# A change to a kernel

A Trainium2 kernel in raw Bass. Each change is traced through the code before it is run; then its result is given, and at the end why.

## The inputs

The reference program's inputs, by name, type and shape:

~~~text
x: float32 [1250, 1024]
src: int32 [20000]
dst: int32 [20000]
L0_gnn_W: float32 [4, 1024, 256]
L0_gnn_a_l: float32 [4, 256]
L0_gnn_a_r: float32 [4, 256]
L0_ffn_rail_maker: float32 [4, 64, 16, 16]
L0_ffn_rail_up_proj: float32 [4, 64, 64, 16]
L0_ffn_w_cproj: float32 [1024, 16384]
L1_gnn_W: float32 [1024, 1024]
L1_gnn_b: float32 [1024]
L1_ffn_w1s: float32 [1024, 256]
L1_ffn_w2s: float32 [1024, 256]
L1_ffn_w3s: float32 [256, 1024]
L1_ffn_W1: float32 [8, 1024, 256]
L1_ffn_W2: float32 [8, 1024, 256]
L1_ffn_W3: float32 [8, 256, 1024]
L1_ffn_Wg: float32 [1024, 8]
~~~

## The kernel

This version passes the check below. Parts that the changes do not touch are left out, as marked.

~~~python
from contextlib import ExitStack
import concourse.bass as bass
from concourse import mybir
F32 = mybir.dt.float32
F32R = mybir.dt.float32r
F16 = mybir.dt.float16
I32 = mybir.dt.int32
U16 = mybir.dt.uint16
ALU = mybir.AluOpType
ACT = mybir.ActivationFunctionType
AX = mybir.AxisListType
NODES = 1250
DIM = 1024
EDGES = 20000
HEADS = 4
P = 125
TILES = NODES // P
CHUNKS = EDGES // P
GROUP = 6
GROUPS = (CHUNKS + GROUP - 1) // GROUP
HALF_C = CHUNKS // 2
HEAD_F = DIM // HEADS
KT = DIM // 128
BANK = 512
RAILS = 64
# ... lines 26 to 28 left out
EXPERTS = 8
INTER = 256
SLOT = 128
SLOTS = (NODES - EXPERTS) // SLOT + EXPERTS
EXTRAS = SLOTS - EXPERTS
SLOPE = 0.2
EPS = 1e-5
FAR = -1e30
# ... lines 37 to 39 left out
XN_UP = 256.0
# ... lines 41 to 45 left out
LARGE = 2048
PICKS = 16
# ... lines 48 to 53 stand in the diff
        self.nc, self.ctx, self.stage = nc, ctx, stage
    def sb(self, name, shape, dt):
        return self.ctx.enter_context(self.nc.sbuf_tensor(f"{self.stage}_{name}", shape, dt))
    def ps(self, name, shape):
        return self.ctx.enter_context(self.nc.psum_tensor(f"{self.stage}_{name}", shape, F32))
    def sem(self, name):
        semaphore = self.nc.alloc_semaphore(f"{self.stage}_{name}")
        self.spent.append(semaphore)
        return semaphore
def recycle(nc):
    nc.clear_and_free_semaphores(list(Core.spent))
    Core.spent.clear()
    nc.all_engine_barrier()
def row_stats(nc, stat_parts, X, t):
    for half in range(2):
        st = nc.vector.bn_stats(stat_parts[:, t, half, :], X[:, t, half * BANK:(half + 1) * BANK])
    return st
SPLIT = (("hi", "hi"), ("hi", "lo"), ("lo", "hi"))
# ... lines 72 to 78 stand in the diff
    with ExitStack() as ctx:
        c = Core(nc, ctx, "open")
        src_f, dst_f = [c.sb(n, [P, 2 * CHUNKS + GROUP], F32) for n in ("src_f", "dst_f")]
# ... lines 82 to 92 stand in the diff
        reach, meets, ups = [short[0][:, k] for k in range(3)]
        downs, up_to, down_to = [short[1][:, k] for k in range(3)]
        begin, before = c.sb("begin", [TILES, 1], F32), c.sb("before", [TILES, TILES], F32)
        low, low1, high = c.sb("low", [TILES, 1], F32), c.sb("low1", [TILES, 1], F32), c.sb("high", [TILES, 1], F32)
# ... lines 97 to 117 stand in the diff
        own, own_low = [early[:, 2 * CHUNKS + k * 8 * RAIL_W:2 * CHUNKS + (k + 1) * 8 * RAIL_W].rearrange("p (r i) -> p r i", r=8)
# ... lines 119 to 123 left out
        lent = room[:, 0:2 * (4096 + 4096 + 512 + 2048)].bitcast(F32)
# ... lines 125 to 132 left out
        ps_z = c.ps("ps_z", [P, 2, BANK])
        iotas, own_set, side_set, ident_zero, ident_set = [c.sem(n) for n in ("iotas", "own_set", "side_set", "ident_zero", "ident_set")]
        edges_in, weights_in, rows_in = c.sem("edges_in"), c.sem("weights_in"), c.sem("rows_in")
# ... lines 136 to 145 left out
        x_turned, z_sum, z_set = c.sem("x_turned"), c.sem("z_sum"), c.sem("z_set")
        z_stored, dots_set = c.sem("z_stored"), c.sem("dots_set")
        deg_set = c.sem("deg_set")
        w_summed, w_tops_set, w_step = c.sem("w_summed"), c.sem("w_tops_set"), c.sem("w_step")
        w_hi_set, w_lo_set, xt_hi_set, xt_lo_set = c.sem("w_hi_set"), c.sem("w_lo_set"), c.sem("xt_hi_set"), c.sem("xt_lo_set")
# ... lines 151 to 158 left out
        with nc.Block() as block:
            @block.sync
            def _(sp):
                def x_load(t):
                    rows_to(sp, X[:, t, :], x[t * P:(t + 1) * P, :], x_in[t])
                sp.dma_start(src_i, src).then_inc(edges_in, 16)
                sp.dma_start(dst_i, dst).then_inc(edges_in, 16)
                sp.dma_start(mk_c, maker.rearrange("(o r) j h i -> (r j) o (h i)", r=8)).then_inc(weights_in, 16)
                sp.dma_start(up_c, up.rearrange("(o r) j h k -> (r j) o (h k)", r=8)).then_inc(weights_in, 16)
                x_load(0)
                x_load(1)
# ... lines 170 to 187 stand in the diff
            def _(pool):
                nc.gpsimd.memset(ident[:], 0.0).then_inc(ident_zero, 1)
                pool.wait_ge(ident_zero, 1)
                nc.gpsimd.affine_select(out=ident[:], in_=ident[:], compare_op=ALU.not_equal, fill=1.0, base=0,
# ... lines 192 to 194 left out
                nc.gpsimd.iota(fill_i, [[GROUP, GROUPS]], base=0, channel_multiplier=0).then_inc(iotas, 1)
                nc.gpsimd.iota(begin_i[:], [[0, 1]], base=0, channel_multiplier=P).then_inc(iotas, 1)
                nc.gpsimd.iota(before_i[:], [[1, TILES]], base=0, channel_multiplier=-1).then_inc(iotas, 1)
                nc.gpsimd.iota(iota_i[:], [[1, NODES]], base=0, channel_multiplier=0).then_inc(iotas, 1)
# ... lines 199 to 219 left out
            def _(dve):
# ... lines 221 to 278 left out
                def spread(n, lo, hi):
                    dve.wait_ge(std_set, n + 1)
                    nc.vector.reciprocal(rstd[:, lo:hi], std[:, lo:hi]).then_inc(rstd_set, 1)
                    dve.wait_ge(rstd_set, n + 1)
# ... lines 283 to 318 left out
                    nc.vector.scalar_tensor_tensor(combs["lo"][:].rearrange("p o h f -> p (o h f)"),
                                                   comb.rearrange("p o f -> p (o f)"), up_scale[:, 0:1].bitcast(F32),
                                                   combs["hi"][:].rearrange("p o h f -> p (o h f)"), ALU.mult,
                                                   ALU.subtract).then_inc(lo_set, 1)
                def w_scales():
# ... lines 324 to 329 left out
                    nc.vector.tensor_scalar(z_down[:], w_two[:].bitcast(F32), 2.0 ** -Z_UP / XN_UP, None, ALU.mult).then_inc(w_step, 1)
                    dve.wait_ge(w_step, 4)
                def w_lo(k):
                    dve.wait_ge(w_hi_set, k + 1)
                    nc.vector.scalar_tensor_tensor(wz_of[k]["lo"], wz[:, k, :], w_up[:, 0:1].bitcast(F32), wz_of[k]["hi"],
                                                   ALU.mult, ALU.subtract).then_inc(w_lo_set, 1)
                def x_lo(n):
                    for h in range(2):
                        dve.wait_ge(xt_hi_set, 2 * n + h + 1)
                        nc.vector.tensor_tensor(xt_of[n % 2]["lo"][:, 4 * h:4 * h + 4, :],
                                                ps_t[:, h, :].rearrange("p (k f) -> p k f", f=128)[:, :, 0:P],
# ... lines 341 to 351 stand in the diff
                                                                 1.0, 0.0, ALU.mult, ALU.add, to[:, t, h:h + 1])
                    dot.then_inc(dots_set, 1)
# ... lines 354 to 356 left out
                spread(0, 0, 2)
# ... lines 358 to 397 left out
            def _(pe):
# ... lines 399 to 418 left out
                def half_z(t, half):
                    pe.wait_ge(xt_lo_set, 2 * t + 2)
# ... lines 421 to 428 stand in the diff
                    pe.wait_ge(xt_lo_set, 2)
                    for k in range(KT):
                        if k == 5:
                            turn(1)
# ... lines 433 to 440 stand in the diff
                def turn_counts(t):
                    pe.wait_ge(f_ready, t + 1)
                    if t + 1 < TILES:
                        pe.wait_ge(xt_lo_set, 2 * t + 4)
                    for j in range(TILES):
                        mm = nc.tensor.transpose(ps_t[0:P, j // 4, (j % 4) * P:(j % 4 + 1) * P],
                                                 count_f[:, j * P:(j + 1) * P], ident[0:P, 0:P])
                    mm.then_inc(turned, 1)
                pe.sem_inc(hot_used, GROUP)
# ... lines 450 to 496 left out
            def _(act):
                def root(n, lo, hi):
                    act.wait_ge(stat_set, 2 * n + 2)
                    nc.scalar.activation(std[:, lo:hi], mean_var[:, lo:hi, 1], ACT.Sqrt, bias=eps_down[:],
                                         scale=XN_UP ** -2).then_inc(std_set, 1)
                def w_sum(k):
# ... lines 503 to 505 left out
                    nc.scalar.activation(w_junk[k % 2], wz[:, k, :], ACT.Abs, accum_out=w_sums[:, k:k + 1]).then_inc(w_summed, 1)
                def w_hi(k):
                    if k >= 2:
                        act.wait_ge(w_lo_set, k - 1)
                    nc.scalar.activation(wz_of[k]["hi"], wz[:, k, :], ACT.Copy, scale=w_up[:, 0:1].bitcast(F32)).then_inc(w_hi_set, 1)
                def x_hi(n):
# ... lines 512 to 517 stand in the diff
                def z_copy(t, half):
                    act.wait_ge(z_sum, 2 * t + half + 1)
# ... lines 520 to 526 stand in the diff
                    for j in range(TILES):
                        cp = nc.scalar.activation(ct[:, j, t * P:(t + 1) * P], ps_t[0:P, j // 4, (j % 4) * P:(j % 4 + 1) * P],
                                                  ACT.Copy, accum_out=deg_part[:, t, j:j + 1])
                    cp.then_inc(tu_ready, 1)
# ... lines 531 to 535 left out
                for b in range(2):
                    up_of = nc.scalar.activation(upb[:, :, b, :], up_c.rearrange("p o (h k) -> p (o h) k", h=HEADS), ACT.Copy,
                                                 scale=side[:, b:b + 1])
# ... lines 539 to 545 left out
                for t in range(TILES):
# ... lines 547 to 574 left out
                    if t == 0:
                        z_copy(t, 1)
                    count_turned(t)
                    if t >= 1:
                        z_copy(t, 1)
                    if t == 1:
# ... lines 581 to 587 stand in the diff
    DEEP = 4
    TAKE_LAG = 3
# ... lines 590 to 597 stand in the diff
        col_a, col_b = [cols[:, :, k].rearrange("p h t -> p t h") for k in range(2)]
        lines, last_lines = c.sb("lines", [2 * (HEADS - 2) * TILES, P], F32), c.sb("last_lines", [2 * TILES, P], F32)
        lines_turned, lines_set, lines_out = c.sem("lines_turned"), c.sem("lines_set"), c.sem("lines_out")
        last_turned, last_set, last_out = c.sem("last_turned"), c.sem("last_set"), c.sem("last_out")
        warm, first_cells = c.sb("warm", [P, 1], F32), c.sb("first_cells", [P, HALF], F32)
        rows_in = [c.sem(f"rows_in{h}") for h in range(HEADS)]
# ... lines 604 to 606 left out
        z_in = [c.sem(f"z_in{k}") for k in range(HEADS)]
        edgeless, maxed, cols_set = c.sem("edgeless"), c.sem("maxed"), c.sem("cols_set")
        rows_turned, rows_set, far_set = c.sem("rows_turned"), c.sem("rows_set"), c.sem("far_set")
        ones_set, root_set, dis_set = c.sem("ones_set"), c.sem("root_set"), c.sem("dis_set")
# ... lines 611 to 616 stand in the diff
        LATE_COLS, LATE_LINES = SWITCH - 6, SWITCH - 4
        ps_line, ps_last = ps[0:2 * (HEADS - 2) * TILES, 6, :], ps[0:2 * TILES, 2, :]
        maxima = [(t, t, 0) for t in range(TILES)] + [(TILES + t, t, h) for t in range(TILES) for h in range(1, LAST)]
        maxima += [(2 * TILES + t, t, LAST) for t in range(TILES)]
        EARLY = LAST * TILES
# ... lines 622 to 627 left out
            return EARLY + j - 2 * TILES + 1
# ... lines 629 to 644 stand in the diff
            dve.wait_ge(cols_set, done + 1)
            nc.vector.scalar_tensor_tensor(peak[at], top[at], SLOPE, top[at], ALU.mult, ALU.max).then_inc(cols_set, 1)
            dve.wait_ge(cols_set, done + 2)
            nc.vector.tensor_tensor(col_a[at], er[at], peak[at], ALU.subtract).then_inc(cols_set, 1)
            nc.vector.scalar_tensor_tensor(col_b[at], er[at], SLOPE, peak[at], ALU.mult, ALU.subtract).then_inc(cols_set, 1)
# ... lines 650 to 669 stand in the diff
                dve.wait_ge(dis_set, 1)
            @block.scalar
            def _(act):
# ... lines 673 to 692 stand in the diff
                def spread(n, col, h):
                    if n >= 2:
                        pe.wait_ge(rows_set, n - 1)
                    for t in range(TILES):
# ... lines 697 to 710 stand in the diff
        def low(m):
            return pieces[m >= LOW_SWITCH][m % 2]
        def arg(m):
            return pieces[m >= SWITCH][2 + m % 2]
# ... lines 715 to 721 left out
        xn = [spare[1][0:P, k * DIM:(k + 1) * DIM] for k in range(2)]
# ... lines 723 to 728 left out
        with nc.Block() as block:
            @block.sync
            def _(sp):
                sp.wait_ge(lines_set, 1)
                sp.dma_start(rows_d[2 * TILES:2 * LAST * TILES], lines[:]).then_inc(lines_out, 16)
# ... lines 734 to 756 stand in the diff
                    h, half, s = body[m]
                    if h >= 1 and half == 0 and s == 0:
                        dve.wait_ge(rows_in[h], 32)
# ... lines 760 to 766 stand in the diff
                    if m >= DEEP:
                        dve.wait_ge(used, m - DEEP + 1)
                    dve.wait_ge(exp_set, m + 1)
                    nc.vector.scalar_tensor_tensor(wt(m), wexp(m), 1.0,
                                                   ct[:, s, half * HALF:(half + 1) * HALF], ALU.min, ALU.mult).then_inc(wt_set, 1)
# ... lines 772 to 831 left out
            def _(act):
                for m in range(STEPS + 1):
                    if m < STEPS:
                        h, half, s = body[m]
                        if h >= 1 and half == 0 and s == 0:
# ... lines 837 to 843 stand in the diff
                        act.wait_ge(arg_set, k + 1)
                        if k >= 2:
                            act.wait_ge(wt_set, k - 1)
                        nc.scalar.activation(wexp(k), arg(k), ACT.Exp).then_inc(exp_set, 1)
                    if m + 1 in LATE_MAX:
                        mask(act, 2 * TILES + LATE_MAX[m + 1])
                    if m == LATE_LINES + 1:
                        act.wait_ge(last_turned, 1)
                        nc.scalar.copy(last_lines[:], ps_last[:, 0:P]).then_inc(last_set, 1)
# ... lines 853 to 858 left out
            def _(pe):
                pe.wait_ge(ones_set, 1)
                for m, (h, half, s) in enumerate(body):
# ... lines 862 to 868 left out
                    if m == LATE_LINES:
                        pe.wait_ge(cols_set, 12)
                        pe.wait_ge(taken, 4 * HALF_T)
                        nc.tensor.transpose(ps_last[:, 0:P], cols[:, LAST].rearrange("p k t -> p (k t)"), ident[0:P, 0:P]).then_inc(last_turned, 1)
                    if m == SWITCH:
                        pe.wait_ge(last_set, 1)
                    if m == LAST * 2 * TILES:
                        pe.wait_ge(ones_set, 2)
# ... lines 877 to 879 left out
                    for d in range(HALF_T):
                        n = g * HALF_T + d
# ... lines 882 to 888 stand in the diff
    K4 = HEADS
    OCTETS = RAILS // 8
    HALF_T = TILES // 2
# ... lines 892 to 916 left out
        hid = [{n: c.sb(f"hid_{n}{k}", [128, HEADS, WN], F16) for n in ("hi", "lo")} for k in range(2)]
# ... lines 918 to 924 left out
        lent = acc[:].rearrange("p a t d -> p (a t d)")
        xn = [rooms[1][0:P, k * DIM:(k + 1) * DIM] for k in range(2)] + [lent[0:P, 0:DIM]]
# ... lines 927 to 934 left out
        xn_set, xt_turned, xt_hi_set, xt_lo_set = [c.sem(n) for n in ("xn_set", "xt_turned", "xt_hi_set", "xt_lo_set")]
# ... lines 936 to 941 left out
        a_hi_set, a_lo_set, w_hi_set, w_lo_set = [c.sem(n) for n in ("a_hi_set", "a_lo_set", "w_hi_set", "w_lo_set")]
# ... lines 943 to 1263 left out
                    nc.vector.tensor_tensor(by_four(stage[t % STAGES]["lo"]), turned(t), by_four(stage[t % STAGES]["hi"]),
                                            ALU.subtract).then_inc(xt_lo_set, 1)
# ... lines 1266 to 1296 left out
                        nc.vector.scalar_tensor_tensor(part["lo"][:, :, PIECES[piece]], raw[END_A[p]][:, :, PIECES[piece]],
                                                       scales["hidden"][:, 0:1], part["hi"][:, :, PIECES[piece]],
                                                       ALU.mult, ALU.subtract).then_inc(a_lo_set, 1)
# ... lines 1300 to 1302 left out
                    nc.vector.scalar_tensor_tensor(part["lo"], b_of[END_W[p]], w_scale[:, k:k + 1].bitcast(F32), part["hi"],
                                                   ALU.mult, ALU.subtract).then_inc(w_lo_set, 1)
# ... lines 1305 to 1319 left out
                    nc.vector.scalar_tensor_tensor(part["lo"][:, :, PIECES[piece]], raw[SOURCE_A[q]][:, :, PIECES[piece]],
                                                   scales["hidden"][:, 0:1], part["hi"][:, :, PIECES[piece]],
                                                   ALU.mult, ALU.subtract).then_inc(a_lo_set, 1)
# ... lines 1323 to 1326 left out
                    nc.vector.scalar_tensor_tensor(part["lo"], b_of[SOURCE_W[q]], w_scale[:, k:k + 1].bitcast(F32), part["hi"],
                                                   ALU.mult, ALU.subtract).then_inc(w_lo_set, 1)
# ... lines 1329 to 1395 left out
                        nc.vector.scalar_tensor_tensor(next_part["lo"][:, k, :], next_land[k],
                                                       next_scales["w_up"][:, 0:1].bitcast(F32), next_part["hi"][:, k, :],
                                                       ALU.mult, ALU.subtract).then_inc(next_lo_set, 1)
# ... lines 1399 to 1644 left out
def graph_layer(nc, X, mean_var, rstd, ident, w_land, w_part, row, scales, counts, dis, indeg, combs, stat_parts, std, eps,
                own, own_scales, Wg, w1s, w2s, w3s, routed, split_two, split_d, spare):
    RING = 3
# ... lines 1648 to 1650 left out
    HALF_T = TILES // 2
    ORDER = list(range(HALF_T, TILES)) + list(range(HALF_T))
    with ExitStack() as ctx:
        c = Core(nc, ctx, "graph")
        xn = [c.sb(f"xn{k}", [P, DIM], F32) for k in range(2)]
        xt = [{n: c.sb(f"xt_{n}{k}", [128, KT, P], F16) for n in ("hi", "lo")} for k in range(2)]
        mixed = c.sb("mixed", [P, 2, BANK], F32)
        cnt = [c.sb(f"cnt{k}", [P, TILES, P], U16) for k in range(RING)]
        cp = [c.sb(f"c_hi{k}", [P, TILES, P], F16) for k in range(RING)]
# ... lines 1660 to 1672 left out
        rstd_up = c.sb("rstd_up", [P, TILES], F32)
        h = {n: c.sb(f"h_{n}", [P, TILES, DIM], F16) for n in ("hi", "lo")}
# ... lines 1675 to 1696 left out
        ps_z = [c.ps(f"ps_z{k}", [P, 2 * BANK]) for k in range(3)]
        cnt_in = [c.sem(f"cnt_in{k}") for k in range(RING)]
        rstd_set = c.sem("rstd_set")
        xn_set, turned, xt_hi_set, xt_lo_set = c.sem("xn_set"), c.sem("xt_turned"), c.sem("xt_hi_set"), c.sem("xt_lo_set")
# ... lines 1701 to 1706 left out
        z_sum, mixed_set, h_hi_set, h_lo_set = c.sem("z_sum"), c.sem("mixed_set"), c.sem("h_hi_set"), c.sem("h_lo_set")
        own_set, c_hi_set = c.sem("own_set"), c.sem("c_hi_set")
        iotas, ones_set, upper_set, flag_set = c.sem("iotas"), c.sem("ones_set"), c.sem("upper_set"), c.sem("flag_set")
# ... lines 1710 to 1866 left out
                        sub = nc.vector.tensor_tensor(xt[t % 2]["lo"][:, 4 * a:4 * a + 4, :], ps_x[a][:, :, 0:P],
                                                      xt[t % 2]["hi"][:, 4 * a:4 * a + 4, :], ALU.subtract)
# ... lines 1869 to 1951 left out
                    nc.vector.scalar_tensor_tensor(own[n]["lo"], shared[n], own_up[:, i:i + 1].bitcast(F32), own[n]["hi"],
                                                   ALU.mult, ALU.subtract).then_inc(own_lo_set, 1)
# ... lines 1954 to 1989 left out
                        nc.vector.scalar_tensor_tensor(h["lo"][:, at, cols], mixed[:, half, :], h_scale[:, at:at + 1],
                                                       h["hi"][:, at, cols], ALU.mult, ALU.subtract).then_inc(h_lo_set, 1)
# ... lines 1992 to 2108 left out
def experts(nc, X_all, mean_var, rstd, std, eps, stat_parts, ident, own_w1g, own_w2, own_w3, up_room, w3_room, own_scales, split_two, split_d, W3, xn_d, out):
# ... lines 2110 to 2112 left out
    XN = 4
    XG = 3
    X = X_all[0:P]
# ... lines 2116 to 2120 left out
        xn = [xn_room[0:P, k, :] for k in range(XN)]
        xt = [c.sb(f"xt{k}", [128, KT, SLOT], F32) for k in range(2)]
# ... lines 2123 to 2126 left out
        lent = [xn_room[:].rearrange("p t d -> p (t d)"), up_room[:, 0:4 * DIM]]
# ... lines 2128 to 2140 left out
        own_gt = {n: c.sb(f"own_gt_{n}", [128, TILES, 2, P], F16) for n in ("hi", "lo")}
# ... lines 2142 to 2173 left out
        low, high = c.sb("low", [P, TILES], F32), c.sb("high", [P, TILES], F32)
# ... lines 2175 to 2627 left out
def program(nc, out, x, src, dst, W0, a_l, a_r, maker, up, cproj, W1g, b1g, w1s, w2s, w3s, W1, W2, W3, Wg):
    Core.spent.clear()
    def scratch(name, shape, dt=F32):
        return nc.dram_tensor(name, shape, dt, kind="Internal").ap()
# ... lines 2632 to 2637 stand in the diff
    with ExitStack() as ctx:
        keep = Core(nc, ctx, "keep")
        X_all = keep.sb("X", [128, TILES, DIM], F32)
        X = X_all[0:P]
        ident = keep.sb("ident", [128, 128], F32)
        mean_var, rstd = keep.sb("mean_var", [P, TILES, 2], F32), keep.sb("rstd", [P, TILES], F32)
        el, er = keep.sb("el", [P, TILES, HEADS], F32), keep.sb("er", [P, TILES, HEADS], F32)
        dis = keep.sb("dis", [P, TILES], F32)
        stat_parts = keep.sb("stat_parts", [P, TILES, 2, 6], F32)
        scales = {n: keep.sb(f"scale_{n}", [128, 1], F32) for n in ("gelu", "hidden", "out")}
        rstd_up = keep.sb("rstd_up", [P, TILES], F32)
        deg, indeg = keep.sb("deg", [P, TILES], F32), keep.sb("indeg", [P, TILES], F32)
        std, eps = keep.sb("std", [P, TILES], F32), keep.sb("eps", [P, 1], F32)
        own_room = keep.sb("own_room", [128, KT * (2 * INTER + EXPERTS)], F32)
        spare = [own_room[:, 0:KT * (INTER + EXPERTS)], own_room[:, KT * (INTER + EXPERTS):]]
# ... lines 2653 to 2666 left out
        combs = {"hi": comb_hi, "lo": c.sb("comb_lo", [128, RAILS // 8, HEADS, 128], F16)}
        with ExitStack() as counting:
# ... lines 2669 to 2678 stand in the diff
        w_part = {n: w_land[k][:].rearrange("p k d -> p (k d)").bitcast(F16).rearrange("p (k d) -> p k d", k=KT)
                  for k, n in enumerate(("hi", "lo"))}
        row = c.sb("row", [128, DIM], F32)
        next_scales = {n: c.sb(n, [128, 1], I32 if n.endswith("up") else F32) for n in ("w_up", "w_down", "h_up", "h_down")}
        rails(nc, X, mean_var, rstd, rstd_up, ident, combs, scales, cproj, stat_parts, w_land, row, next_scales, W1g, b1g, std, eps, spare, xt_d, ps)
# ... lines 2684 to 2718 left out
~~~

## The check

Each version is built for the chip and then run in the instruction-level simulator with its race detector on. The run must end, and the outputs must be finite and agree with the reference within bounds. A version can fail by a data race, a semaphore race, a deadlock, NaN or inf, wrong values, a read of memory that it has not written, or a refusal by the build. The simulator fills memory that was never written with NaN and refuses most reads of bytes that still belong to an earlier tile.

## Change 1, to the kernel above

~~~diff
--- before.py
+++ after.py
@@ -48,6 +48,20 @@
 GATE_DOWN = 28
 PART = KT * INTER
 OUT_DOWN = 2.0 ** (GATE_DOWN - 2 * W_UP) / XN_UP
+EARLY_F = DIM - HEAD_F
+KEPT = TILES - 2
+def desk_places():
+    a, b, z = NODES, NODES, TILES * (HEAD_F + 1)
+    lent = 3 * a + b + 3 * z
+    row_a = [0, a, 2 * a, lent + 3 * b]
+    row_b = [3 * a] + [lent + k * b for k in range(3)]
+    zh = [3 * a + b + k * z for k in range(3)] + [lent + 3 * b + a]
+    w_last = lent
+    xt = [lent + KT * HEAD_F + k * KT * P for k in range(4)]
+    rows = xt[3] + KT * P
+    return {"row_a": row_a, "row_b": row_b, "zh": zh, "w": lent - 6 * DIM, "w_last": w_last, "xt": xt, "rows": rows,
+            "z": rows + 2 * HEAD_F, "size": lent + 3 * b + a + z}
+DESK = desk_places()
 class Core:
     spent = []
     def __init__(self, nc, ctx, stage):
@@ -72,7 +86,7 @@
 def rows_to(queue, to, source, done):
     queue.dma_start(to[0:WIDE], source[0:WIDE]).then_inc(done, 16)
     queue.dma_start(to[WIDE:P], source[WIDE:P]).then_inc(done, 16)
-def opening(nc, ident, room, counts, ct, cnt, deg, indeg, X_all, x, w, a_l, a_r, z_d, el, er, src, dst, maker, up, combs, scales, spare, eps):
+def opening(nc, ident, room, counts, ct, cnt, deg, indeg, X_all, x, w, a_l, a_r, z_d, el, er, src, dst, maker, up, combs, scales, spare, eps, desk, xz_d, z_down):
     OCTETS = RAILS // 8
     LATE = 6
     X = X_all[0:P]
@@ -82,11 +96,11 @@
         early = room[:, 2 * (4096 + 4096 + 512 + 2048):2 * TILES * NODES].bitcast(F32)
         src_i, dst_i = [early[0:P, k * CHUNKS:(k + 1) * CHUNKS].bitcast(I32) for k in range(2)]
         ends_col = c.sb("ends_col", [HALF_C, 4], F32)
-        iota_i = c.sb("iota_i", [P, NODES], I32)
+        hot_src = [desk[0:P, k * 625:(k + 1) * 625].bitcast(F16) for k in range(GROUP)]
+        iota_i = desk[0:P, GROUP * 625:GROUP * 625 + NODES].bitcast(I32)
+        iota_h = desk[0:P, GROUP * 625 + NODES:GROUP * 625 + NODES + 625].bitcast(F16)
         zeros_h = c.sb("zeros_h", [P, P], F16)
-        iota_h = c.sb("iota_h", [P, NODES], F16)
-        hot_src = [c.sb(f"hot_src{k}", [P, NODES], F16) for k in range(GROUP)]
-        hot_dst = [c.sb(f"hot_dst{k}", [P, P], F16) for k in range(GROUP)]
+        hot_dst = [desk[0:P, GROUP * 625 + NODES + 625 + k * 64:GROUP * 625 + NODES + 625 + (k + 1) * 64].bitcast(F16)[:, 0:P] for k in range(GROUP)]
         short = [hot_src[k][0:TILES, 0:6 * CHUNKS].bitcast(F32).rearrange("p (a f) -> p a f", a=3) for k in range(3)]
         up_i, down_i = short[2][:, 0].bitcast(I32), short[2][:, 1].bitcast(I32)
         begin_i, before_i = c.sb("begin_i", [TILES, 1], I32), c.sb("before_i", [TILES, TILES], I32)
@@ -97,21 +111,25 @@
         last, span, width = [c.sb(n, [TILES, 1], F32) for n in ("last", "span", "width")]
         bounds = c.sb("bounds", [TILES, 3], I32)
         warm = c.sb("warm", [1, 1], F32)
-        wz = c.sb("wz", [128, KT, DIM], F32)
-        rows = c.sb("rows", [128, 2, DIM], F32)
+        wz = desk[:, DESK["w"]:DESK["w"] + KT * DIM].rearrange("p (k d) -> p k d", k=KT)
+        rows = desk[:, DESK["xt"][2]:DESK["xt"][2] + 2 * EARLY_F].rearrange("p (s f) -> p s f", s=2)
+        rows_last = desk[:, DESK["rows"]:DESK["rows"] + 2 * HEAD_F].rearrange("p (s f) -> p s f", s=2)
         stat = c.sb("stat", [P, TILES, 2, 6], F32)
         mean_var, std, rstd = c.sb("mean_var", [P, TILES, 2], F32), c.sb("std", [P, TILES], F32), c.sb("rstd", [P, TILES], F32)
-        xn = c.sb("xn", [P, DIM], F32)
-        xt = [c.sb(f"xt{k}", [128, 2, KT, P], F16) for k in range(2)]
+        xn = spare[1][0:P, DIM:2 * DIM]
+        xt = [desk[:, DESK["xt"][k]:DESK["xt"][k] + KT * P].bitcast(F16).rearrange("p (n k f) -> p n k f", n=2, k=KT) for k in range(2)]
         xt_of = [{"hi": xt[k][:, 0], "lo": xt[k][:, 1]} for k in range(2)]
         parts = [(spare[0][:, k * DIM:(k + 1) * DIM] if k < 2 else wz[:, k - 2, :]).bitcast(F16) for k in range(KT)]
         wz_of = [{"hi": parts[k][:, 0:DIM], "lo": parts[k][:, DIM:2 * DIM]} for k in range(KT)]
-        w_junk = [spare[1][:, (2 + k) * BANK:(3 + k) * BANK].bitcast(mybir.dt.bfloat16) for k in range(2)]
+        w_junk = [desk[:, a:a + BANK].bitcast(mybir.dt.bfloat16) for a in (DESK["xt"][1], DESK["z"])]
         w_sums, w_tops = c.sb("w_sums", [128, KT], F32), c.sb("w_tops", [128, KT + 1], F32)
         w_peak, w_two, w_up = c.sb("w_peak", [128, 1], F32), c.sb("w_two", [128, 1], I32), c.sb("w_up", [128, 1], I32)
-        z_down, eps_down = c.sb("z_down", [128, 1], F32), c.sb("eps_down", [P, 1], F32)
-        z = c.sb("z", [P, DIM], F32)
+        eps_down = c.sb("eps_down", [P, 1], F32)
+        z = desk[0:P, DESK["z"]:DESK["z"] + EARLY_F]
         mixed = spare[1][0:P, 0:DIM].bitcast(mybir.dt.bfloat16).rearrange("p (s h f) -> p s h f", s=2, h=HEADS)
+        w_packed, xt_stored = c.sem("w_packed"), [c.sem(f"xt_stored{k}") for k in range(2)]
+        HALVES = (slice(0, BANK), slice(BANK, EARLY_F))
+        HEADS_OF = ((0, 1), (2,))
         deg_part = c.sb("deg_part", [P, TILES, TILES], F32)
         fill_i, fill, over = [early[0:TILES, 2 * CHUNKS + 16 * RAIL_W + k * 32:2 * CHUNKS + 16 * RAIL_W + k * 32 + GROUPS] for k in range(3)]
         fill_i = fill_i.bitcast(I32)
@@ -170,18 +188,29 @@
                 for k in range(KT):
                     sp.dma_start(wz[:, k, :], w[k * 128:(k + 1) * 128, :]).then_inc(wz_in[k], 16)
                 for n, row in enumerate((a_l, a_r)):
-                    sp.dma_start(rows[:, n, :], row.partition_broadcast(128)).then_inc(rows_in, 16)
+                    sp.dma_start(rows[:, n, :], row[0:EARLY_F].partition_broadcast(128)).then_inc(rows_in, 16)
+                    sp.dma_start(rows_last[:, n, :], row[EARLY_F:DIM].partition_broadcast(128)).then_inc(rows_in, 16)
                 for t in range(2, LATE):
                     x_load(t)
+                sp.wait_ge(w_lo_set, KT)
+                for lo, hi, room_of in ((0, 2, spare[0][:, 0:2 * DIM]), (2, KT, desk[:, DESK["w"]:DESK["w"] + 6 * DIM])):
+                    sp.dma_start(desk[:, DESK["w_last"] + lo * HEAD_F:DESK["w_last"] + hi * HEAD_F].bitcast(F16).rearrange("p (k n f) -> p k n f", n=2, f=HEAD_F),
+                                 room_of.bitcast(F16).rearrange("p (k n f) -> p k n f", n=2, f=DIM)[:, :, :, EARLY_F:DIM]).then_inc(w_packed, 16)
                 for t in range(TILES):
+                    if t < KEPT:
+                        sp.wait_ge(xt_lo_set, 2 * t + 2)
+                        sp.dma_start(xz_d[t], desk[:, DESK["xt"][t % 2]:DESK["xt"][t % 2] + KT * P]).then_inc(xt_stored[t % 2], 16)
                     sp.wait_ge(u_ready, t + 1)
                     rows_to(sp, counts[t * P:(t + 1) * P, :], cnt[:, t, :], u_stored)
                     sp.wait_ge(z_set, 2 * t + 2)
-                    rows_to(sp, z_d[t * P:(t + 1) * P, :], z[:], z_stored)
+                    rows_to(sp, z_d[t * P:(t + 1) * P, 0:EARLY_F], z[:], z_stored)
                     if t == 2:
                         sp.wait_ge(lo_set, 1)
                         for n in range(LATE, TILES):
                             x_load(n)
+                sp.wait_ge(w_packed, 32)
+                for k in range(2):
+                    sp.wait_ge(xt_stored[k], 16 * KEPT // 2)
                 sp.wait_ge(u_stored, 32 * TILES)
                 sp.wait_ge(z_stored, 32 * TILES)
             @block.gpsimd
@@ -341,11 +370,11 @@
                                                 xt_of[n % 2]["hi"][:, 4 * h:4 * h + 4, :], ALU.subtract).then_inc(xt_lo_set, 1)
                 def dots(t, half):
                     if t == 0:
-                        dve.wait_ge(rows_in, 32)
+                        dve.wait_ge(rows_in, 64)
                     if t or half:
                         dve.wait_ge(dots_set, 2 * t + half)
                     dve.wait_ge(z_set, 2 * t + half + 1)
-                    for h in (2 * half, 2 * half + 1):
+                    for h in HEADS_OF[half]:
                         f = slice(h * HEAD_F, (h + 1) * HEAD_F)
                         for side_of, to in enumerate((el, er)):
                             dot = nc.vector.tensor_tensor_reduce(mixed[:, side_of, h, :], z[:, f], rows[0:P, side_of, f],
@@ -421,8 +450,8 @@
                     pe.wait_ge(z_set, 2 * t + half - 1)
                     for k in range(KT):
                         for x_part, w_part in SPLIT:
-                            mm = nc.tensor.matmul(ps_z[:, half, :], xt_of[t % 2][x_part][:, k, :],
-                                                  wz_of[k][w_part][:, half * BANK:(half + 1) * BANK],
+                            mm = nc.tensor.matmul(ps_z[:, half, 0:HEAD_F * len(HEADS_OF[half])], xt_of[t % 2][x_part][:, k, :],
+                                                  wz_of[k][w_part][:, HALVES[half]],
                                                   start=(k == 0 and x_part == w_part), stop=(k == KT - 1 and x_part == "lo"))
                     mm.then_inc(z_sum, 1)
                 def first_z():
@@ -433,8 +462,8 @@
                         pe.wait_ge(w_lo_set, k + 1)
                         for half in range(2):
                             for x_part, w_part in SPLIT:
-                                mm = nc.tensor.matmul(ps_z[:, half, :], xt_of[0][x_part][:, k, :],
-                                                      wz_of[k][w_part][:, half * BANK:(half + 1) * BANK],
+                                mm = nc.tensor.matmul(ps_z[:, half, 0:HEAD_F * len(HEADS_OF[half])], xt_of[0][x_part][:, k, :],
+                                                      wz_of[k][w_part][:, HALVES[half]],
                                                       start=(k == 0 and x_part == w_part), stop=(k == KT - 1 and x_part == "lo"))
                             if k == KT - 1:
                                 mm.then_inc(z_sum, 1)
@@ -512,6 +541,7 @@
                     act.wait_ge(x_turned, n + 1)
                     if n >= 2:
                         act.wait_ge(z_sum, 2 * n - 2)
+                        act.wait_ge(xt_stored[n % 2], 16 * (n // 2))
                     for h in range(2):
                         nc.scalar.copy(xt_of[n % 2]["hi"][:, 4 * h:4 * h + 4, :],
                                        ps_t[:, h, :].rearrange("p (k f) -> p k f", f=128)[:, :, 0:P]).then_inc(xt_hi_set, 1)
@@ -520,7 +550,7 @@
                     if t >= 1:
                         act.wait_ge(z_stored, 32 * t)
                         act.wait_ge(dots_set, 2 * t - 1 + half)
-                    nc.scalar.activation(z[:, half * BANK:(half + 1) * BANK], ps_z[:, half, :], ACT.Copy,
+                    nc.scalar.activation(z[:, HALVES[half]], ps_z[:, half, 0:HEAD_F * len(HEADS_OF[half])], ACT.Copy,
                                          scale=z_down[0:P, 0:1]).then_inc(z_set, 1)
                 def count_turned(t):
                     act.wait_ge(turned, t + 1)
@@ -581,7 +611,7 @@
                         act.wait_ge(scale_step, 3)
                         nc.scalar.activation(combs["hi"][:].rearrange("p o h f -> p (o h f)"), comb.rearrange("p o f -> p (o f)"),
                                              ACT.Copy, scale=up_scale[:, 0:1].bitcast(F32)).then_inc(hi_set, 1)
-def attention(nc, X, ident, ct, cnt, z_d, el, er, deg, dis, stat_parts, spare, mean_var, std, rstd, rstd_up, eps, ps, rows_d):
+def attention(nc, X, ident, ct, cnt, z_d, el, er, deg, dis, stat_parts, spare, mean_var, std, rstd, rstd_up, eps, ps, rows_d, desk, xz_d, z_down):
     HALF_T = TILES // 2
     HALF = HALF_T * P
     ZW = HEAD_F + 1
@@ -590,8 +620,17 @@
     BANKS = 8
     with ExitStack() as ctx:
         c = Core(nc, ctx, "att")
-        row_a, row_b = c.sb("row_a", [P, HEADS, NODES], F32), c.sb("row_b", [P, HEADS, NODES], F32)
-        zh = c.sb("zh", [P, HEADS, TILES, ZW], F32)
+        row_a = [desk[0:P, a:a + NODES] for a in DESK["row_a"]]
+        row_b = [desk[0:P, a:a + NODES] for a in DESK["row_b"]]
+        zh = [desk[0:P, a:a + TILES * ZW].rearrange("p (t f) -> p t f", f=ZW) for a in DESK["zh"]]
+        w_last = desk[:, DESK["w_last"]:DESK["w_last"] + KT * HEAD_F].bitcast(F16).rearrange("p (k n f) -> p k n f", n=2, f=HEAD_F)
+        rows_last = desk[0:P, DESK["rows"]:DESK["rows"] + 2 * HEAD_F].rearrange("p (s f) -> p s f", s=2)
+        xt = [desk[:, DESK["xt"][k]:DESK["xt"][k] + KT * P] for k in (1, 0, 2, 3)]
+        xt_of = [b.bitcast(F16).rearrange("p (n k f) -> p n k f", n=2, k=KT) for b in xt]
+        z_last = [desk[0:P, DESK["z"] + k * HEAD_F:DESK["z"] + (k + 1) * HEAD_F] for k in range(2)]
+        z_order = [TILES - 1, TILES - 2] + list(range(TILES - 2))
+        xt_in = [c.sem(f"xt_in{k}") for k in range(4)]
+        z_sum, z_set, z_dots, z_stored = [c.sem(n) for n in ("z_sum", "z_set", "z_dots", "z_stored")]
         max_el, top, peak = [c.sb(n, [P, TILES, HEADS], F32) for n in ("max_el", "top", "peak")]
         el_low = c.sb("el_low", [P, TILES, HEADS], F32)
         cols = c.sb("cols", [P, HEADS, 2, TILES], F32)
@@ -611,6 +650,8 @@
         no_edge = [spare[k][0:P, 0:NODES] for k in range(2)]
         junk = [spare[k][0:P, NODES:NODES + NODES // 2].bitcast(mybir.dt.bfloat16) for k in range(2)]
         ps_row = [ps[:, 3 * k:3 * k + 3, :] for k in range(2)]
+        ps_z = [ps[0:P, 6 + k, 0:HEAD_F] for k in range(2)]
+        dot_junk = [spare[k][0:P, NODES + NODES // 2:NODES + NODES // 2 + HEAD_F // 2].bitcast(mybir.dt.bfloat16) for k in range(2)]
         LAST = HEADS - 1
         SWITCH, LOW_SWITCH = 5 * TILES, 3 * TILES
         LATE_MAX = {2 + 9 * t // 2: t for t in range(TILES)}
@@ -629,16 +670,26 @@
         def maximum(dve, n):
             m, t, h = maxima[n]
             dve.wait_ge(edgeless, m + 1)
-            dve.wait_ge(rows_set, h + 1)
+            dve.wait_ge(rows_set, (1, 2, 3, 6)[h])
             to = n % 2 if n < EARLY else 0
             if n >= 2:
                 dve.wait_ge(maxed, n - 1 if n < EARLY else n)
-            nc.vector.tensor_tensor_reduce(junk[to], row_a[:, h, :], no_edge[m % 2], 1.0, FAR,
+            nc.vector.tensor_tensor_reduce(junk[to], row_a[h], no_edge[m % 2], 1.0, FAR,
                                            ALU.subtract, ALU.max, max_el[:, t, h:h + 1]).then_inc(maxed, 1)
         def mask(act, m):
             if m >= 2:
                 act.wait_ge(maxed, used_masks(m - 2))
             nc.scalar.activation(no_edge[m % 2], cnt[:, m % TILES, :], ACT.Relu, bias=far[:], scale=FAR).then_inc(edgeless, 1)
+        DOTS_AT = {2 * i + 3: i for i in range(TILES)}
+        Z_COPY_AT = {n if n < TILES else TILES + (n - TILES) // 2: i for n, i in DOTS_AT.items()}
+        def last_dots(dve, i):
+            dve.wait_ge(z_set, i + 1)
+            if i >= 1:
+                dve.wait_ge(z_dots, i)
+            for k, to in enumerate((el, er)):
+                dot = nc.vector.tensor_tensor_reduce(dot_junk[k], z_last[i % 2], rows_last[:, k, :], 1.0, 0.0, ALU.mult, ALU.add,
+                                                     to[:, z_order[i], LAST:HEADS])
+            dot.then_inc(z_dots, 1)
         def columns_of(dve, lo, hi, done):
             at = (slice(None), slice(None), slice(lo, hi))
             nc.vector.tensor_tensor(top[at], max_el[at], er[at], ALU.add).then_inc(cols_set, 1)
@@ -650,20 +701,43 @@
         with nc.Block() as block:
             @block.sync
             def _(sp):
-                for h in range(LAST):
-                    rows_to(sp, zh[:, h, :, 0:HEAD_F], z_d.rearrange("(t p) (h f) -> p h t f", p=P, h=HEADS)[:, h], z_in[h])
+                def xt_load(i):
+                    if i >= 4:
+                        sp.wait_ge(z_sum, i - 3)
+                    sp.dma_start(xt[i % 4], xz_d[z_order[i]]).then_inc(xt_in[i % 4], 16)
+                def z_store(i):
+                    t = z_order[i]
+                    sp.wait_ge(z_set, i + 1)
+                    rows_to(sp, z_d[t * P:(t + 1) * P, LAST * HEAD_F:DIM], z_last[i % 2], z_stored)
+                def z_load(h):
+                    rows_to(sp, zh[h][:, :, 0:HEAD_F], z_d.rearrange("(t p) (h f) -> p h t f", p=P, h=HEADS)[:, h], z_in[h])
+                xt_load(2)
+                xt_load(3)
+                z_load(0)
+                for i in range(TILES):
+                    if 4 <= i + 4 < TILES:
+                        xt_load(i + 4)
+                    z_store(i)
+                    if i in (4, 8):
+                        z_load(i // 4)
             @block.gpsimd
             def _(pool):
-                nc.gpsimd.memset(zh[:, 0:LAST, :, HEAD_F:ZW], 1.0).then_inc(ones_set, 1)
+                for h in range(LAST):
+                    one = nc.gpsimd.memset(zh[h][:, :, HEAD_F:ZW], 1.0)
+                one.then_inc(ones_set, 1)
             @block.vector
             def _(dve):
                 nc.vector.memset(far[:], -FAR).then_inc(far_set, 1)
-                nc.vector.tensor_scalar(el_low[:], el[:], SLOPE, None, ALU.mult)
+                nc.vector.tensor_scalar(el_low[:, :, 0:LAST], el[:, :, 0:LAST], SLOPE, None, ALU.mult)
                 for n in range(EARLY):
                     maximum(dve, n)
                     if n == FIRST_COLS:
                         dve.wait_ge(maxed, TILES)
                         columns_of(dve, 0, 1, 0)
+                    if n in DOTS_AT:
+                        last_dots(dve, DOTS_AT[n])
+                dve.wait_ge(z_dots, TILES)
+                nc.vector.tensor_scalar(el_low[:, :, LAST:HEADS], el[:, :, LAST:HEADS], SLOPE, None, ALU.mult)
                 dve.wait_ge(maxed, EARLY)
                 dve.wait_ge(root_set, 1)
                 nc.vector.reciprocal(dis[:], root[:]).then_inc(dis_set, 1)
@@ -673,20 +747,29 @@
                 def take_rows(n, row, h):
                     act.wait_ge(rows_turned, n + 1)
                     for a, w in ((0, 4), (4, 4), (8, TILES - 8)):
-                        cp = nc.scalar.copy(row[:, h, a * P:(a + w) * P], ps_row[n % 2][0:P, a // 4, 0:w * P])
+                        cp = nc.scalar.copy(row[h][:, a * P:(a + w) * P], ps_row[n % 2][0:P, a // 4, 0:w * P])
                     cp.then_inc(rows_set, 1)
+                def z_copy(i):
+                    act.wait_ge(z_sum, i + 1)
+                    if i >= 2:
+                        act.wait_ge(z_dots, i - 1)
+                        act.wait_ge(z_stored, 32 * (i - 1))
+                    nc.scalar.activation(z_last[i % 2], ps_z[i % 2], ACT.Copy, scale=z_down[0:P, 0:1]).then_inc(z_set, 1)
                 nc.scalar.activation(root[:], deg[:], ACT.Sqrt, bias=1.0).then_inc(root_set, 1)
                 act.wait_ge(far_set, 1)
                 mask(act, 0)
                 take_rows(0, row_a, 0)
                 for m in range(1, 2 * TILES):
                     mask(act, m)
-                    if m in (7, 9, 10):
-                        take_rows({7: 1, 9: 2, 10: 3}[m], row_a, {7: 1, 9: 2, 10: 3}[m])
-                    if m == TILES + 4:
-                        take_rows(HEADS, row_a, 0)
+                    if m in Z_COPY_AT:
+                        z_copy(Z_COPY_AT[m])
+                    if m in (1, 2):
+                        take_rows(m, row_a, m)
                     if m == TILES + 6:
-                        take_rows(HEADS + 1, row_b, 0)
+                        take_rows(3, row_a, 0)
+                    if m == TILES + 7:
+                        take_rows(4, row_b, 0)
+                take_rows(5, row_a, LAST)
                 nc.scalar.activation(warm[:], far[:], ACT.Exp, scale=-1.0)
             @block.tensor
             def _(pe):
@@ -697,14 +780,29 @@
                         mm = nc.tensor.transpose(ps_row[n % 2][:, t // 4, (t % 4) * P:(t % 4 + 1) * P],
                                                  col[:, t, h:h + 1].broadcast_to((P, 128)), ident[0:P, 0:P])
                     mm.then_inc(rows_turned, 1)
-                for h in range(HEADS):
-                    spread(h, el, h)
+                def last_z(i):
+                    if i >= 2:
+                        pe.wait_ge(xt_in[i % 4], 16 * ((i + 2) // 4))
+                        pe.wait_ge(z_set, i - 1)
+                    for k in range(KT):
+                        for x_part, w_part in SPLIT:
+                            mm = nc.tensor.matmul(ps_z[i % 2], xt_of[i % 4][:, x_part == "lo", k, :], w_last[:, k, w_part == "lo", :],
+                                                  start=(k == 0 and x_part == w_part), stop=(k == KT - 1 and x_part == "lo"))
+                    mm.then_inc(z_sum, 1)
+                spread(0, el, 0)
+                spread(1, el, 1)
+                last_z(0)
+                spread(2, el, 2)
+                for i in range(1, TILES):
+                    last_z(i)
                 pe.wait_ge(cols_set, 4)
-                spread(HEADS, col_a, 0)
-                spread(HEADS + 1, col_b, 0)
+                spread(3, col_a, 0)
+                spread(4, col_b, 0)
+                pe.wait_ge(z_dots, TILES)
+                spread(5, el, LAST)
         cells = cnt[:].rearrange("p t d -> p (t d)").bitcast(F32)
-        rows_of = [row_b[:, h, :] for h in (LAST - 1, LAST)]
-        sums_of = zh[:, LAST].rearrange("p t f -> p (t f)")
+        rows_of = [row_b[h] for h in (LAST - 1, LAST)]
+        sums_of = zh[LAST].rearrange("p t f -> p (t f)")
         pieces = [[rows_of[0][:, k * HALF:(k + 1) * HALF] for k in range(2)] + [first_cells[:], spare[1][0:P, NODES:NODES + HALF]]
                   + [rows_of[1][:, k * HALF:(k + 1) * HALF] for k in range(2)] + [sums_of[:, k * HALF:(k + 1) * HALF] for k in range(DEEP)],
                   [cells[:, k * HALF:(k + 1) * HALF] for k in range(6 + DEEP)]]
@@ -734,23 +832,24 @@
                 sp.wait_ge(lines_out, 16)
                 by_row = rows_d.rearrange("(h k t) p -> h k (t p)", h=HEADS, k=2)
                 def rows_back(h):
-                    sp.dma_start(row_a[:, h, :], by_row[h, 0].partition_broadcast(P)).then_inc(rows_in[h], 16)
+                    sp.dma_start(row_a[h], by_row[h, 0].partition_broadcast(P)).then_inc(rows_in[h], 16)
                     if h == LAST - 1:
                         sp.wait_ge(arg_set, LOW_SWITCH)
                     if h == LAST:
                         sp.wait_ge(used, SWITCH)
-                    sp.dma_start(row_b[:, h, :], by_row[h, 1].partition_broadcast(P)).then_inc(rows_in[h], 16)
+                    sp.dma_start(row_b[h], by_row[h, 1].partition_broadcast(P)).then_inc(rows_in[h], 16)
                 for h in range(1, LAST):
                     rows_back(h)
                 sp.wait_ge(last_set, 1)
                 sp.dma_start(rows_d[2 * LAST * TILES:2 * HEADS * TILES], last_lines[:]).then_inc(last_out, 16)
                 sp.wait_ge(last_out, 16)
                 rows_back(LAST)
-                rows_to(sp, zh[:, LAST, :, 0:HEAD_F], z_d.rearrange("(t p) (h f) -> p h t f", p=P, h=HEADS)[:, LAST], z_in[LAST])
+                sp.wait_ge(z_stored, 32 * TILES)
+                rows_to(sp, zh[LAST][:, :, 0:HEAD_F], z_d.rearrange("(t p) (h f) -> p h t f", p=P, h=HEADS)[:, LAST], z_in[LAST])
             @block.gpsimd
             def _(pool):
                 pool.wait_ge(used, SWITCH)
-                nc.gpsimd.memset(zh[:, LAST, :, HEAD_F:ZW], 1.0).then_inc(ones_set, 1)
+                nc.gpsimd.memset(zh[LAST][:, :, HEAD_F:ZW], 1.0).then_inc(ones_set, 1)
             @block.vector
             def _(dve):
                 def argument(m):
@@ -760,7 +859,7 @@
                     dve.wait_ge(low_set, m + 1)
                     if m >= 2:
                         dve.wait_ge(exp_set, m - 1)
-                    nc.vector.scalar_tensor_tensor(arg(m), row_a[:, h, half * HALF:(half + 1) * HALF],
+                    nc.vector.scalar_tensor_tensor(arg(m), row_a[h][:, half * HALF:(half + 1) * HALF],
                                                    el[:, s, h:h + 1], low(m), ALU.add, ALU.max).then_inc(arg_set, 1)
                 def weigh(m):
                     h, half, s = body[m]
@@ -837,7 +936,7 @@
                             act.wait_ge(rows_in[h], 32)
                         if m >= 2:
                             act.wait_ge(arg_set, m - 1)
-                        nc.scalar.activation(low(m), row_b[:, h, half * HALF:(half + 1) * HALF], ACT.Identity,
+                        nc.scalar.activation(low(m), row_b[h][:, half * HALF:(half + 1) * HALF], ACT.Identity,
                                              bias=el_low[:, s, h:h + 1]).then_inc(low_set, 1)
                     if m >= 1:
                         k = m - 1
@@ -882,7 +981,7 @@
                         if s == 0 and n >= BANKS:
                             pe.wait_ge(taken, n - BANKS + 1)
                         mm = nc.tensor.matmul(ps_o[:, bank(g, d), 0:ZW], wt(m)[:, d * P:(d + 1) * P],
-                                              zh[:, h, s, :], start=(s == 0), stop=(s == TILES - 1))
+                                              zh[h][:, s, :], start=(s == 0), stop=(s == TILES - 1))
                     mm.then_inc(used, 1)
 def rails(nc, X, mean_var, rstd, rstd_up, ident, combs, scales, cproj, stat_parts, w_land, row, next_scales, w_next, bias, std, eps, rooms, xt_d, ps):
     W = 2 * P
@@ -2632,6 +2731,7 @@
     counts = scratch("counts", (NODES, NODES), U16)
     z_d = scratch("z_d", (NODES, DIM))
     xn_d = scratch("xn_d", (NODES, DIM))
+    xz_d = scratch("xz_d", (KEPT, 128, KT * P))
     rows_d = scratch("rows_d", (2 * HEADS * TILES, P))
     split_d = scratch("split_d", (EXPERTS, 128, 4 * PART), F16)
     xt_d = scratch("xt_d", (2, 128, TILES, RAILS // 8 * P), F16)
@@ -2669,10 +2769,12 @@
             c = Core(nc, counting, "counts")
             room = c.sb("room", [128, 2 * TILES * NODES], U16)
             ct, cnt = [room[0:P, k * TILES * NODES:(k + 1) * TILES * NODES].rearrange("p (t d) -> p t d", t=TILES) for k in range(2)]
-            opening(nc, ident, room, counts, ct, cnt, deg, indeg, X_all, x, W0, a_l, a_r, z_d, el, er, src, dst, maker, up, combs, scales, spare, eps)
+            desk = c.sb("desk", [128, DESK["size"]], F32)
+            z_down = c.sb("z_down", [128, 1], F32)
+            opening(nc, ident, room, counts, ct, cnt, deg, indeg, X_all, x, W0, a_l, a_r, z_d, el, er, src, dst, maker, up, combs, scales, spare, eps, desk, xz_d, z_down)
             wide = ctx.enter_context(ExitStack())
             ps = Core(nc, wide, "wide").ps("ps", [128, 8, BANK])
-            attention(nc, X, ident, ct, cnt, z_d, el, er, deg, dis, stat_parts, spare, mean_var, std, rstd, rstd_up, eps, ps, rows_d)
+            attention(nc, X, ident, ct, cnt, z_d, el, er, deg, dis, stat_parts, spare, mean_var, std, rstd, rstd_up, eps, ps, rows_d, desk, xz_d, z_down)
         recycle(nc)
         c = Core(nc, early, "carried")
         w_land = [c.sb(f"w_land{k}", [128, HEADS, DIM], F32) for k in range(2)]
~~~

### Trace

1. The hunks in order.
   - `desk_places`/`DESK`: offsets, in fp32 columns, into one shared tile.
   - `opening`: takes `desk`, `xz_d`, `z_down`; `hot_src`, `iota_i`, `iota_h`, `hot_dst`, `wz`, `rows`, `xt`, `z`, `w_junk` become desk views; `xn` moves to `spare[1]`; new semaphores `w_packed`, `xt_stored[2]`.
   - Sync queue: packs the last head's W, stores xt tiles 0 to 7, stores only 768 columns of z.
   - `dots`, `half_z`, `first_z`, `z_copy`: three heads. `x_hi`: waits for `xt_stored`.
   - `attention`: `row_a`, `row_b`, `zh` become lists of desk views; new `last_z`, `z_copy`, `last_dots`, `z_store`, `xt_load`; PSUM banks 6 and 7; semaphores `xt_in[4]`, `z_sum`, `z_set`, `z_dots`, `z_stored`; row spreads renumbered.
   - Second block: the indexing follows the lists, and one wait on `z_stored` is added.
   - `program`: `xz_d`, `desk`, `z_down`.

2. Desk offsets: `lent` = 3750+1250+7710 = 12710. `row_a` = 0, 1250, 2500, 16460. `row_b` = 3750, 12710, 13960, 15210. `zh` = 5000, 7570, 10140, 17710. `w` = 6566, `w_last` = 12710, `xt` = 14758, 15758, 16758, 17758, `rows` = 18758, `z` = 19270, `size` = 20280.

3. Does the opening overlay itself? `hot_dst` ends at 5625+384 = 6009, below 6566. `wz` covers 6566 to 14758, exactly up to `xt[0]`. `rows` covers 16758 to 18294, `rows_last` 18758 to 19270, and `z` ends at 20038. `w_junk` borrows `xt[1]` and `z`. PE reaches `turn(1)` only after `w_lo_set` 5, and z is copied after the sums of W are used, so both loans have ended.

4. Space: 81120 bytes of desk replace 81152 in the opening (5000+2500+15000+1500+32768+8192+4096+8000+4096) and 20000+20000+41120 = 81120 in attention. Growth is nil.

5. The W pack: the target 12710 to 14758 is `wz[:, 6:8]`, raw W. `sp.wait_ge(w_lo_set, KT)` comes after the last raw read, since `w_lo(k)` waits for `w_hi_set` k+1. Parts 2 to 7 occupy `wz[:, 0:6]`, the source range. The (k n f) shapes agree. The end wait `w_packed` 32 closes it.

6. The xt stores: `x_hi(n)` waits for `xt_stored[n % 2]` at 16*(n//2); n=2 needs 16, n=9 needs 64. Each parity's next store needs that very `x_hi`, so only one store per semaphore is in flight. The end waits are 16*8//2 = 64. Could this wait lock? The z of tile n-3 is set before `half_z(n-2, 1)`, and `x_hi(n)` already waits for that. The `u_ready` producers are left out; no cycle shows in the printed lines.

7. Attention's xt ring: i=0 is tile 9 in desk slot 1, i=1 is tile 8 in desk slot 0, and `z_order` agrees. `last_z` waits 16*((i+2)//4): i=2 gives 16, i=4 gives 16, i=6 gives 32, i=9 gives 32. `xt_load(6)` waits for `z_sum` 3, the end of `last_z(2)`. Each slot has its own semaphore, so the counts are sound.

8. The schedule: `Z_COPY_AT` = 3:0, 5:1, 7:2, 9:3, 10:4, 11:5, 12:6, 13:7, 14:8, 15:9. Dots i follow maxima n = 2i+3. At n=3 DVE needs mask 3 and then `z_set` 1; ACT gives both at m=3. At n=21 it needs mask 15 and `z_copy(9)`, both at m=15. `z_copy(9)` needs `z_dots` 8, from n=17 on mask 13. PE's `last_z(9)` needs `z_set` 8, from m=13. Spread 5 needs `z_dots` 10 and `rows_set` 4. No cycle is visible; `FIRST_COLS` is left out.

9. PSUM: the row spreads use banks 0 to 5 and `ps_z` uses 6 and 7. `last_z(i)` waits for `z_set` i-1, the copy of i-2 out of the same bank. fp32 PSUM is read by ACT, and bank reuse is ordered.

10. `z_last` has two slots. The writer is `z_copy(i)` on ACT, and the readers are `last_dots` and the store. The store code is `sp.wait_ge(z_set, i + 1)` then `rows_to(sp, ..., z_last[i % 2], z_stored)`: two DMAs of 16, so 32 per tile, all on the single semaphore `z_stored`. The rewrite waits `act.wait_ge(z_stored, 32 * (i - 1))`. Is that count enough to show that store i-2 has landed?
   - i=2, at m=7: the wait is 32, meant for store 0.
   - Store 1 is issued once `z_set` reaches 2, which `z_copy(1)` gives at m=5, before `z_copy(2)`. Between the stores SP waits only for `z_sum` 2 (in `xt_load(5)`) and `z_set` 2. Nothing waits for store 0 to complete.
   - So up to four DMAs, 64 increments, can be in flight while the wait asks for 32. Some from store 0 and some from store 1 can meet it.

   The Trainium skill's DMA page states exactly this: completion is not FIFO per issuing engine, and two DMAs in flight that share one semaphore can pass a wait before the earlier has landed; it asks for one semaphore per in-flight slot. `z_dots` orders only the vector reads. The opening's `z_copy` with 32*t differs: its z has one slot, and store t is issued only after that wait has passed, so one tile's pair is in flight at a time.

11. The consequence of step 10: `z_copy(2)` may overwrite `z_last[0]` while store 0 still reads it. The same holds for i=3 (64, with stores 1 and 2 out) up to i=9 (256, with stores 7 and 8 out).

12. The block edge: the first block's SP never waits for `z_stored`. Stores 8 and 9 may be running when the second block begins. `sums_of` is `zh[3]`, whose 625-column pieces 2 and 3 cover 18960 to 20210, over `z_last` (19270 to 19782). These pieces are step buffers used before `SWITCH`. The only later wait, `sp.wait_ge(z_stored, 32 * TILES)`, stands near the end of SP's stream, so it does not order the vector writes. This is a second hazard, a data race, met later. The definition of `wt` is left out, but the pieces list places the buffers.

13. Other overlays: `row_a[3]` (16460 to 17710) is written by `take_rows(5)`, after spread 5 waited for `z_dots` 10, so all xt reads are done. `row_b[1]` and `row_b[2]` overwrite `w_last` in the second block. The split `el_low` covers head 3 after `z_dots` 10. These close.

14. Weighing: layout, space and values hold up. Two faults remain. The shared `z_stored` with two stores in flight is met first, at `z_copy(2)`, and comes from the program's ordering whatever the timing. The unordered reuse of `z_last` by the step buffers comes in the next block. The forecast is a semaphore race at the `z_stored` wait, with a data race as the alternative report.

Verdict before the run: it fails with a semaphore race (chance of passing: 9 in 100).

### Result

The version failed with a semaphore race.

~~~text
SemaphoreRace: Activation (I-4273) waits for semaphore $179 att_z_stored >= 32, which can be met by SP (I-4014) (incremented it to 16), SP (I-4015) (incremented it to 32) and also by SP (I-4019) (incremented it to 48), SP (I-4020) (incremented it to 64): on hardware the wait may pass after either.
~~~

## Trying a fix

Step 10 found it: SP I-4014 and I-4015 are store 0, I-4019 and I-4020 store 1, and Activation's `att_z_stored >= 32` is `z_copy(2)`. Each `z_last` slot needs its own semaphore. Step 12's missing wait at the block edge is mended too.

~~~diff
--- before.py
+++ after.py
@@ -631,5 +631,6 @@
         z_order = [TILES - 1, TILES - 2] + list(range(TILES - 2))
         xt_in = [c.sem(f"xt_in{k}") for k in range(4)]
-        z_sum, z_set, z_dots, z_stored = [c.sem(n) for n in ("z_sum", "z_set", "z_dots", "z_stored")]
+        z_sum, z_set, z_dots = [c.sem(n) for n in ("z_sum", "z_set", "z_dots")]
+        z_stored = [c.sem(f"z_stored{k}") for k in range(2)]
         max_el, top, peak = [c.sb(n, [P, TILES, HEADS], F32) for n in ("max_el", "top", "peak")]
         el_low = c.sb("el_low", [P, TILES, HEADS], F32)
@@ -709,5 +710,5 @@
                     t = z_order[i]
                     sp.wait_ge(z_set, i + 1)
-                    rows_to(sp, z_d[t * P:(t + 1) * P, LAST * HEAD_F:DIM], z_last[i % 2], z_stored)
+                    rows_to(sp, z_d[t * P:(t + 1) * P, LAST * HEAD_F:DIM], z_last[i % 2], z_stored[i % 2])
                 def z_load(h):
                     rows_to(sp, zh[h][:, :, 0:HEAD_F], z_d.rearrange("(t p) (h f) -> p h t f", p=P, h=HEADS)[:, h], z_in[h])
@@ -721,4 +722,6 @@
                     if i in (4, 8):
                         z_load(i // 4)
+                for k in range(2):
+                    sp.wait_ge(z_stored[k], 32 * TILES // 2)
             @block.gpsimd
             def _(pool):
@@ -754,5 +757,5 @@
                     if i >= 2:
                         act.wait_ge(z_dots, i - 1)
-                        act.wait_ge(z_stored, 32 * (i - 1))
+                        act.wait_ge(z_stored[i % 2], 32 * (i // 2))
                     nc.scalar.activation(z_last[i % 2], ps_z[i % 2], ACT.Copy, scale=z_down[0:P, 0:1]).then_inc(z_set, 1)
                 nc.scalar.activation(root[:], deg[:], ACT.Sqrt, bias=1.0).then_inc(root_set, 1)
@@ -845,5 +848,4 @@
                 sp.wait_ge(last_out, 16)
                 rows_back(LAST)
-                sp.wait_ge(z_stored, 32 * TILES)
                 rows_to(sp, zh[LAST][:, :, 0:HEAD_F], z_d.rearrange("(t p) (h f) -> p h t f", p=P, h=HEADS)[:, LAST], z_in[LAST])
             @block.gpsimd
~~~

Store i+2 follows `z_copy(i + 2)`, which now waits for every increment of its slot's earlier stores: 32 at i=2 and 3, 128 at i=8 and 9. Each slot ends at 160, and SP waits for both before the second block, covering the `z_d` reload and the step buffers. One more semaphore is used. The waits add no visible cycle; the risk is an overlay or a left-out line that the first fault hid. Chance of passing: 77 in 100.

The patched version passed the check.

The pass confirms that the simulator meets neither race once each `z_last` slot has its own semaphore and SP drains both; the patched version was not run on a chip. It cures the fault and keeps the change whole. What it gives up is the overlap of stores 8 and 9 with the second block. The drain answers step 12's hazard, but no run tested that hunk alone. The printed lines show no other place to mend.

## Why change 1 failed

The deciding rule is the Trainium skill's DMA page: two DMAs in flight on one semaphore can fill each other's count, and it asks for one semaphore per in-flight slot. Before the change attention stored no z, and the opening's single buffer kept one tile's pair in flight. By that page a chip could pass the wait early, and `z_copy(2)` could then overwrite `z_last[0]` while store 0 still reads it (not run).

The trace in hindsight. The forecast of the trace was right, and step 10 decided it. Recounted, steps 10 and 11 hold: 32 at i=2 with up to 64 increments in flight, and 256 for i=9. Step 12 rests on the left-out definition of `wt`; its overlap, 18960 to 20210 over 19270 to 19782, is right, but no message reports that race. Step 8 left `FIRST_COLS` unseen; the pass of the patched version, with the same schedule, settles the doubt about deadlock for the simulator.

To carry over. When a ring of buffers is stored by DMA on one semaphore and a later store can be issued before an earlier one has landed, check whether increments of the later store can meet the wait that frees the earlier slot; a semaphore per slot keeps the counts apart.
